# A change to a kernel

A Trainium2 kernel in raw Bass. Each change is traced through the code before it is run; then its result is given, and at the end why.

## The inputs

From the reference program:

~~~python
kernel_name = 'mk_xattn_ffn_d2_seqx_r8_87b434'
~~~

The reference program's inputs, by name, type and shape:

~~~text
x: float32 [32, 64, 512]
ctx_4096: float32 [32, 64, 512]
L0_xattn_Wq: float32 [512, 4096]
L0_xattn_bq: float32 [4096]
L0_xattn_Wkv: float32 [512, 2048]
L0_xattn_bkv: float32 [2048]
L0_xattn_Wo: float32 [4096, 512]
L0_xattn_bo: float32 [512]
L0_ffn_gate_w: float32 [512, 8]
L0_ffn_up_w: float32 [512, 1024]
L0_ffn_down_w: float32 [1024, 512]
L0_ffn_fc1_w: float32 [512, 256]
L0_ffn_fc2_w: float32 [256, 512]
L0_ffn_expert_w: float32 [256, 256]
L0_ffn_ln_gamma: float32 [512]
L0_ffn_ln_beta: float32 [512]
L1_xattn_wq: float32 [512, 512]
L1_xattn_wk: float32 [128, 512]
L1_xattn_wv: float32 [128, 512]
L1_xattn_wo: float32 [512, 512]
L1_xattn_ln_w: float32 [512]
L1_ffn_W_gate: float32 [512, 8]
L1_ffn_b_gate: float32 [8]
L1_ffn_W_e: float32 [8, 512, 512]
L1_ffn_b_e: float32 [8, 512]
~~~

## The kernel

This version passes the check below. Parts that the changes do not touch are left out, as marked.

~~~python
from contextlib import ExitStack
import concourse.bass as bass
from concourse import mybir
F32 = mybir.dt.float32
F16 = mybir.dt.float16
U32 = mybir.dt.uint32
ACT = mybir.ActivationFunctionType
ALU = mybir.AluOpType
AX = mybir.AxisListType
ds = bass.ds
P = 128
D = 512
KC = D // P
NTOK = 32 * 64
NT = NTOK // P
NC = 4
CH = NTOK // NC
TC = CH // P
BC = CH // 64
NG = 8
HG = 4
# ... lines 22 to 27 left out
UN = 1.0 / WS
UN2 = UN * UN
PS = 64.0
SC0 = UN2 * P ** -0.5
SC1 = UN2 * HD1 ** -0.5
# ... lines 33 to 36 left out
def w(eng, sem, value):
    if not (isinstance(value, int) and value <= 0):
# ... lines 39 to 41 left out
def build(nc, x, ctxT, wB, wX, biasB, bo, gam, bet, lnw, be, bg, w_split, out):
    with ExitStack() as stack:
# ... lines 44 to 47 left out
        banks = [stack.enter_context(nc.psum_tensor(f"bank{i}", [P, 512], F32))[:, :] for i in range(8)]
        banks16 = [b.bitcast(F16) for b in banks]
        X = sb("X", NT * D, F32).rearrange("p (t d) -> p t d", t=NT)
        CT = sb("CT", NC * 2 * KC * CH).rearrange("p (c s k n) -> p c s k n", c=NC, s=2, k=KC)
# ... lines 52 to 80 left out
        XT = R1.rearrange("p (c s k n) -> p c s k n", c=NC, s=2, k=KC)
        GW = 10240
# ... lines 83 to 91 left out
        oT = R4[:, 9216:13312].rearrange("p (s h n) -> p s h n", s=2, h=HG)
# ... lines 93 to 112 left out
        ks = R4[:, 6144:7168].rearrange("p (g j s d) -> p g j s d", g=NG, j=2, s=4)
        qT1 = R4[:, 7168:9216].rearrange("p (b t l) -> p b t l", b=2, t=16)
        kT1 = R4[:, 9216:10240].rearrange("p (g n) -> p g n", g=NG)
# ... lines 116 to 124 left out
        x_in = [sem(f"x_in{c}") for c in range(NC)]
# ... lines 126 to 130 left out
        id_zero, id_ready, bias_ready, bo_added = sem("id_zero"), sem("id_ready"), sem("bias_ready"), sem("bo_added")
        n_bn, n_mv, n_arg, n_ln, n_r0, n_a, n_a2, n_b, n_r = (sem("n_" + s) for s in "bn mv arg ln r0 a a2 b r".split())
        n_xn, n_hi, n_lo, n_turned, n_stored = (sem("n_" + s) for s in "xn hi lo turned stored".split())
        p_mm, p_hi, p_lo = sem("p_mm"), sem("p_hi"), sem("p_lo")
        s_mm, s_max, s_sub, s_exp, s_sum, s_rec, s_prob, s_phi, s_plo = (
            sem("s_" + s) for s in "mm max sub exp sum rec prob phi plo".split())
        t_mm, t_ev = sem("t_mm"), sem("t_ev")
        o_mm, o_hi, o_lo = sem("o_mm"), sem("o_hi"), sem("o_lo")
        y_mm, y_add = sem("y_mm"), sem("y_add")
        u_mm, u_rel, u_sq, u_hi, u_lo = (sem("u_" + s) for s in "mm rel sq hi lo".split())
        g_mm, g_top, g_sum = sem("g_mm"), sem("g_top"), sem("g_sum")
        f_mm, f_rt, f_y, f_t, f_g, f_b, f_add = (sem("f_" + s) for s in "mm rt y t g b add".split())
# ... lines 143 to 148 left out
        a_to, a_toev, a_y, a_add = (sem("a_" + s) for s in "to toev y add".split())
# ... lines 150 to 168 left out
        def _(sp):
# ... lines 170 to 176 left out
            def kp(k):
                return k[1] if isinstance(k, tuple) else k % 2
# ... lines 179 to 190 left out
            for c in range(2, NC):
# ... lines 192 to 197 left out
            def spare(k, x, conv_before):
                piece(k, wX[ds(x, 1)].rearrange("a p n -> (a p) n") if not isinstance(x, int) else wX[x], conv_before)
            def store(x, conv):
                sp.wait_ge(w_lo, conv + 1)
                dst = w_split[ds(x, 1)].rearrange("a p n -> (a p) n") if not isinstance(x, int) else w_split[x]
                sp.dma_start(dst, staged).then_inc(st_out, 16)
            spare(EX0, 0, EX0 - 1)
            with sp.Fori(0, 3) as i:
                for par in range(2):
                    for j in range(5):
                        k = 5 * par + j
                        slot, before = (None, (k + 1) % 2), i * 10 + (10 + k)
                        if j < 3:
                            a, b = cuts[j]
                            piece(slot, wB[ds(i * 2 + 2 + par, 1), :, a:b].rearrange("a p n -> (a p) n"), before)
                        else:
                            spare(slot, i * 4 + (2 * par + j - 2), before)
                        if j == 0:
                            store(i * 4 + 2 * par, before)
                        if j == 4:
                            store(i * 4 + (2 * par + 1), before)
# ... lines 219 to 223 left out
            sp.wait_ge(bo_added, NT)
# ... lines 225 to 247 left out
            sp.wait_ge(n_lo, NT + TC)
# ... lines 249 to 251 left out
            sp.wait_ge(u_mm, 12 * NC)
            expert(4)
            expert(5)
            sp.wait_ge(f_mm, 2 * NT)
            for e in (2, 3, 6, 7):
                expert(e)
            with sp.Fori(0, NT) as n:
                sp.wait_ge(x_done, n + 1)
                sp.dma_start(out[ds(n * P, P), :], X[:, ds(n, 1), :].rearrange("p a d -> p (a d)")).then_inc(out_done, 16)
            sp.wait_ge(out_done, 16 * NT)
        @block.gpsimd
        def _(pool):
# ... lines 264 to 270 left out
            def split(conv, src, hi, lo, scale=WS, row_scale=None):
# ... lines 272 to 279 left out
                g.tensor_scalar(hi, src, 1.0, 1.0, ALU.mult, ALU.mult).then_inc(w_hi, 1)
                pool.wait_ge(w_hi, conv + 1)
                g.tensor_tensor(lo, src, hi, ALU.subtract).then_inc(w_lo, 1)
# ... lines 283 to 286 left out
            def split_fine(conv, src, hi, lo, scale):
# ... lines 288 to 296 left out
                for q in cuts:
                    last = g.tensor_scalar(hi[:, q], src[:, q], 1.0, 1.0, ALU.mult, ALU.mult)
                last.then_inc(w_hi, 1)
                pool.wait_ge(w_hi, conv + 1)
                for q in cuts:
                    last = g.tensor_tensor(lo[:, q], src[:, q], hi[:, q], ALU.subtract)
# ... lines 303 to 309 left out
            def group_piece(k, slot, arrivals, par, j):
                alone(pool, raw_in[slot], arrivals * 16)
                off, n = ((0, 2048), (4096, 1024), (6144, 2048))[j]
                hi, lo = halves(R2, GW * par + off, n)
                split(k, raw[:, slot, 0:n], hi, lo)
            def add_bo(c):
                for t in range(c * TC, (c + 1) * TC):
                    pool.wait_ge(n_xn, t + 1)
                    g.tensor_tensor(X[:, t, :], X[:, t, :], bob, ALU.add).then_inc(bo_added, 1)
# ... lines 319 to 337 left out
            def spare_piece(conv, slot, arrivals, stored, row_scale=None):
                alone(pool, raw_in[slot], arrivals * 16)
                src, hi, lo = raw[:, slot, :], staged[:, 0:2048], staged[:, 2048:4096]
# ... lines 341 to 350 left out
                g.tensor_scalar(hi, src, 1.0, 1.0, ALU.mult, ALU.mult).then_inc(w_hi, 1)
                pool.wait_ge(w_hi, conv + 1)
                g.tensor_tensor(lo, src, hi, ALU.subtract).then_inc(w_lo, 1)
# ... lines 354 to 357 left out
            pool.wait_ge(n_lo, NT)
            spare_piece(EX0, EX0 % 2, EX0 // 2 - 1, None, row_scale=lnwT)
            with pool.Fori(0, 3) as i:
                for par in range(2):
                    pool.wait_ge(y_mm, i * 32 + 16 * (par + 1))
                    for j in range(5):
                        k = 5 * par + j
                        conv, slot, arrivals = i * 10 + (11 + k), (k + 1) % 2, i * 5 + ((11 + k) // 2 - 1)
                        if j < 3:
                            group_piece(conv, slot, arrivals, par, j)
                        else:
                            spare_piece(conv, slot, arrivals, i * 4 + (2 * par + j - 2))
# ... lines 370 to 372 left out
            pool.wait_ge(u_mm, 12 * NC)
            pool.wait_ge(g_mm, NC)
            g.memset(ks[:, :, :, 3, :], 0.0).then_inc(z_ready, 1)
            g.memset(qs[:, :, 3, :], 0.0).then_inc(z_ready, 1)
            pool.wait_ge(f_mm, 2 * NT)
            pool.wait_ge(n_lo, 2 * NT + 1)
# ... lines 379 to 381 left out
            def add_experts(n):
                for e in range(1, NE):
# ... lines 384 to 386 left out
                    g.tensor_tensor(acc, acc, tmp[:, e % 2, :], ALU.add).then_inc(e_acc, 1)
                pool.wait_ge(e_acc, n * (NE - 1) + NE - 1)
                xt = X[:, ds(n, 1), :].rearrange("p a d -> p (a d)")
                g.tensor_tensor(xt, xt, acc, ALU.add).then_inc(x_done, 1)
            add_experts(0)
            with pool.Fori(1, NT) as n:
                add_experts(n)
        def newton(dve, s, k, n, sem_r0, sem_a, sem_a2, sem_b, sem_r):
# ... lines 395 to 400 left out
            nc.vector.tensor_scalar(a_, b_, -0.5, 1.5, ALU.mult, ALU.add).then_inc(sem_b, 1)
# ... lines 402 to 416 left out
        def chunk_var(dve, c):
# ... lines 418 to 421 left out
            nc.vector.tensor_scalar(croot[:, 0:TC], cmv[:, :, 1], EPS, None, ALU.add).then_inc(n_arg, 1)
# ... lines 423 to 426 left out
        def chunk_xn(dve, n, t, xt, buf):
            if t >= 2:
                dve.wait_ge(n_lo, n - 1)
            nc.vector.tensor_scalar(buf[:, t % 2, :], xt, cmv[:, t, 0:1], croot[:, 5 * TC + t:5 * TC + t + 1],
                                    ALU.subtract, ALU.mult).then_inc(n_xn, 1)
        def tile_lo(dve, n, par, src, turned=None):
            dve.wait_ge(n_hi, n + 1)
            w(dve, n_turned, n - 1 if turned is None else turned)
            nc.vector.tensor_tensor(xs[:, par, 1, :], src, xs[:, par, 0, :], ALU.subtract).then_inc(n_lo, 1)
        def tile_hi(act, n, par, src, turned=None):
            act.wait_ge(n_xn, n + 1)
            w(act, n_turned, n - 1 if turned is None else turned)
            nc.scalar.activation(xs[:, par, 0, :], src, ACT.Copy).then_inc(n_hi, 1)
        def tile_turn(pe, n, par, bank, stored):
            pe.wait_ge(n_lo, n + 1)
            w(pe, n_stored, stored)
            for sk in range(2 * KC):
                last = pe.transpose(banks16[bank][:, sk * P:(sk + 1) * P],
                                    xs[:, par, sk // KC, (sk % KC) * P:(sk % KC + 1) * P], ident)
# ... lines 446 to 450 left out
        def norm_stats(dve, n, par, xt, rms=False):
            s = stat[:, 16 * par:16 * par + 16]
            nc.vector.bn_stats(s[:, 0:6], xt).then_inc(n_bn, 1)
# ... lines 454 to 456 left out
            nc.vector.tensor_scalar(s[:, 8:9], s[:, 7:8], 1.0 + EPS if rms else 1.0, EPS * EPS if rms else EPS,
                                    ALU.mult, ALU.add).then_inc(n_arg, 1)
        def norm_root(act, n, par):
            root(act, stat[:, 16 * par + 8:16 * par + 14], 1, n - 24, n_arg, n_ln, n_r0)
        def norm_apply(dve, n, par, xt, buf):
            s = stat[:, 16 * par:16 * par + 16]
            newton(dve, s[:, 8:14], 1, n - 24, n_r0, n_a, n_a2, n_b, n_r)
            nc.vector.tensor_scalar(buf, xt, s[:, 6:7], s[:, 13:14], ALU.subtract, ALU.mult).then_inc(n_xn, 1)
        def attn_stat(n):
            return n * 2 + 30 if not isinstance(n, int) or n > 1 else 32 + n
        def ffn_stat(n):
            return n * 2 + 35 if not isinstance(n, int) or n < NT - 2 else 48 + n
        def attn_turn(n):
            return n * 2 + 31 if not isinstance(n, int) or n > 0 else 32
        def ffn_turn(n):
            return n * 2 + 34 if not isinstance(n, int) or n < NT - 1 else 63
        def n_is_first(n):
            return isinstance(n, int) and n == 0
        def has(n, back):
            return not isinstance(n, int) or 0 <= n - back < NT
        def x_tile(n):
            return X[:, n, :] if isinstance(n, int) else X[:, ds(n, 1), :].rearrange("p a d -> p (a d)")
        @block.tensor
        def _(pe):
            pe.wait_ge(id_ready, 1)
            def group3(dst, pairs, incs, last_needs=None):
                m = len(pairs) * len(PASSES)
                k = 0
                for a, b in pairs:
                    if k == m - len(PASSES) and last_needs is not None:
                        pe.wait_ge(*last_needs)
                    for sa, sb_ in PASSES:
                        last = pe.matmul(dst, a(sa), b(sb_), start=(k == 0), stop=(k == m - 1))
                        k += 1
                if incs is not None:
                    last.then_inc(incs, 1)
                return last
            def b_proj(s, c, par, j, place=None):
                n = s * 6 + (j if place is None else place)
                w(pe, p_lo, n - 1)
                if isinstance(s, int) and 0 < s < NC and j == 4:
                    pe.wait_ge(w_lo, s + 4)
                if j < 5:
                    W_ = WBq[par] if j < 4 else WBkv[par]
                    src = XT if j < 4 else CT
                    cols = slice(j * P, (j + 1) * P) if j < 4 else slice(0, P)
                    group3(banks[j % 2], [(lambda p, k=k: W_[:, p, k, cols], lambda p, k=k: src[:, c, p, k, :])
                                          for k in range(KC)], p_mm)
                else:
                    for t in range(TC):
                        last = group3(banks[1][:, t * P:(t + 1) * P],
                                      [(lambda p, k=k: CT[:, c, p, k, t * P:(t + 1) * P],
                                        lambda p, k=k: WBkv[par][:, p, k, P:2 * P]) for k in range(KC)], None)
                    last.then_inc(p_mm, 1)
            def b_scores(s, hf):
                for blk in range(8):
                    b, hp = 4 * hf + blk // 2, blk % 2
                    last = group3(banks[2 + hf][:, blk * 64:(blk + 1) * 64],
                                  [(lambda p: qT[:, p, b, 2 * hp:2 * hp + 2, :].rearrange("p h l -> p (h l)"),
                                    lambda p: kT[:, p, b * 64:(b + 1) * 64])], None)
                last.then_inc(s_mm, 1)
            def b_turn(s, hf):
                pe.wait_ge(s_plo, s * 2 + hf + 1)
                for blk in range(8):
                    last = pe.transpose(banks16[4 + hf][:, blk * P:(blk + 1) * P],
                                        PPb[:, 8 * hf + blk].rearrange("p s m -> p (s m)"), ident)
                last.then_inc(t_mm, 1)
            def b_pv(s, jb):
                pe.wait_ge(t_ev, s * 2 + jb // 2 + 1)
                if jb == 0:
# ... lines 527 to 532 stand in the diff
                    for p in range(2):
                        last = pe.matmul(out_v[:, :, bb, :], V[:, b, p, :],
# ... lines 535 to 544 stand in the diff
                if kind == UP:
                    pe.wait_ge(u_rel, c * 8 + m + 1)
                else:
                    pe.wait_ge(u_lo, c * 12 + q + 1)
            def ffn_job(c, q):
                kind, m = JOBS[q]
                if q >= 2:
                    bank_read(c, q - 2)
                if isinstance(c, int) and c == 0 and kind != UP:
                    pe.wait_ge(*((fc1_in, 16) if kind == FC1 else (ex_in, 32)))
                wt, src, n = {UP: (Wup, T1, KC), FC1: (Wfc1, T1, KC), EX: (Wex, xlT, 2)}[kind]
                if q == 5:
                    for t in range(TC):
                        mm = group3(banks[5][:, t * NE:(t + 1) * NE],
                                    [(lambda p, k=k: T1[:, p, k, t * P:(t + 1) * P],
                                      lambda p, k=k: Wg0[:, p, k, :]) for k in range(KC)], None)
                    mm.then_inc(g_mm, 1)
                    pe.wait_ge(u_lo, c * 12 + 4)
                group3(banks[q % 2], [(lambda p, k=k: wt[:, p, k, m * P:(m + 1) * P], lambda p, k=k: src[:, p, k, :])
                                      for k in range(n)], u_mm)
            def b_step(s, c, par, last, norm=None, split=None):
                def turn(t):
                    if norm is not None:
                        tile_turn(pe, norm + t, t % 2, 2 + t % 2, norm + t - 1)
# ... lines 569 to 578 stand in the diff
                    b_pv(s, 1)
                    turn(0)
                    turn(1)
                    b_pv(s, 2)
                    b_pv(s, 3)
                    b_out(s, par, 0)
                    b_out(s, par, 1)
                    turn(2)
                    turn(3)
                    b_out(s, par, 2)
                    b_out(s, par, 3)
                    pe.wait_ge(n_stored, norm + TC)
                    return
                def proj(j):
# ... lines 593 to 615 stand in the diff
            pe.wait_ge(ctx_lo, 1)
            pe.wait_ge(z_ready, 1)
            for place, j in enumerate(FIRST):
                if place == 2:
                    for t in range(TC):
                        tile_turn(pe, t, t % 2, 2 + t % 2, t - 1)
                    pe.wait_ge(n_stored, TC)
                    pe.wait_ge(w0_lo, 2)
                if place == 4:
                    pe.wait_ge(w0_lo, 3)
                b_proj(0, 0, 0, j, place)
                if place >= 4:
                    for t in (0, 1) if place == 4 else (2, 3):
                        tile_turn(pe, TC + t, t % 2, 2 + t % 2, TC + t - 1)
            pe.wait_ge(n_stored, 2 * TC)
            for s in range(NC):
                b_step(s, s, 0, False, (s + 2) * TC if s < 2 else None, conv_of_group(1, 2) + 1 if s == NC - 1 else None)
            with pe.Fori(0, 3) as i:
                for k in range(8):
                    split = i * 10 + (conv_of_group(2 + k // NC, 2) + 1) if k % NC == NC - 1 else None
                    b_step(i * 8 + (NC + k), k % NC, 1 - k // NC, False, None, split)
            for s in range(28, 32):
                b_step(s, s % NC, 1, s == 31, NT if s == 31 else None)
            def ffn_chunk(c, last):
                for q in range(12):
                    ffn_job(c, q)
                for t in range(TC):
                    if t >= 2:
                        pe.wait_ge(f_y, c * TC + t - 1)
                    bd, bf = (6, 7) if t % 2 == 0 else (2, 3)
                    tt = slice(t * P, (t + 1) * P)
                    if t == 0 and isinstance(c, int):
                        pe.wait_ge(dn_in, 32)
                        pe.wait_ge(fc2_in, 16)
                    if t == 0:
                        pe.wait_ge(u_lo, c * 12 + 11)
                    group3(banks[bd], [(lambda p, k=k: hT[:, p, k, tt], lambda p, k=k: Wdn[:, p, k, :])
                                       for k in range(INT // P)], f_mm, (u_lo, c * 12 + 12) if t == 0 else None)
                    group3(banks[bf], [(lambda p, k=k: eoT[:, p, k, tt], lambda p, k=k: Wfc2[:, p, k, :])
                                       for k in range(2)], f_mm)
                    n = c * TC + NT + TC
                    if last and t == 0:
                        tile_turn(pe, 32, 0, 4, 32)
                    elif not last and t < 2:
                        for u in (2 * t, 2 * t + 1):
                            tile_turn(pe, n + u, u % 2, 4 + u % 2, n + (u - 1))
                if not last:
                    pe.wait_ge(n_stored, n + TC)
            pe.wait_ge(up_in, 32)
            ffn_chunk(0, False)
            with pe.Fori(1, NC - 1) as c:
                ffn_chunk(c, False)
            ffn_chunk(NC - 1, True)
            def project(n, ctx_t, tt):
                pe.wait_ge(n_stored, attn_turn(n) + 1)
                group3(banks[0], [(lambda p, k=k: tt[:, p, k, :], lambda p, k=k: Wq1[:, p, k, :]) for k in range(KC)], a_q)
                group3(banks[1][:, 0:256], [(lambda p, k=k: ctx_t(p, k), lambda p, k=k: Wkv1[:, p, k, :])
# ... lines 673 to 680 left out
            def turn_k(n):
                pe.wait_ge(a_kdup, n + 1)
                for g in range(NG):
# ... lines 684 to 709 left out
            def weigh_v(n, b):
# ... lines 711 to 713 left out
                for blk in range(16):
                    g = blk % NG
# ... lines 716 to 727 left out
            def output(n):
                pe.wait_ge(a_toev, n + 1)
                group3(banks[0], [(lambda p, qu=qu: oT1[:, 2 * p + qu // 2, qu % 2, :], lambda p, qu=qu: Wo1[:, p, qu, :])
                                  for qu in range(4)], a_y)
            def gate(n, tt):
                pe.wait_ge(n_stored, ffn_turn(n) + 1)
                group3(banks[7][:, 0:NE], [(lambda p, k=k: tt[:, p, k, :], lambda p, k=k: Wg1[:, p, k, :])
                                           for k in range(KC)], r_mm)
            def expert(n, e, tt):
                if isinstance(n, int) and n == 0:
                    pe.wait_ge(we_in[e], 16)
                if not (isinstance(n, int) and n == 0 and e < 2):
                    pe.wait_ge(e_bias, n * NE + e - 1 if e > 0 else n * NE)
                group3(banks[2 + e % 2], [(lambda p, k=k: tt[:, p, k, :], lambda p, k=k: We[e][:, p, k, :])
# ... lines 742 to 806 left out
            for n in range(NT - 2, NT):
                attn_step(n, n % 2, ctx_tile(n + 1) if n < NT - 1 else None)
            n = NT - 1
# ... lines 810 to 816 left out
        def _(act):
# ... lines 818 to 828 left out
            def bias_col(g, a):
                return biases[:, ds(g + a, 1)] if not isinstance(g, int) else biases[:, g + a:g + a + 1]
            def proj_hi(s, g, j, place=None):
                alone(act, p_mm, s * 6 + (j if place is None else place) + 1)
                if j < 4:
                    sc.activation(qT[:, 0, :, j, :], banks[j % 2].rearrange("p (b l) -> p b l", l=64), ACT.Identity, bias=bias_col(g * HG, j)).then_inc(p_hi, 1)
                elif j == 4:
                    sc.activation(kT[:, 0, :], banks[0], ACT.Identity, bias=bias_col(g, 32)).then_inc(p_hi, 1)
                else:
                    v = banks[1].rearrange("p (t d) -> p t d", t=TC)
                    for odd in range(2):
                        for half in range(2):
                            last = sc.activation(V[64 * half:64 * half + 64, odd:BC:2, 0, :],
                                                 v[64 * odd:64 * odd + 64], ACT.Copy, scale=UN)
                    last.then_inc(p_hi, 1)
            def o_part(s, g, jb):
                alone(act, o_mm, s * 4 + jb + 1)
                sc.activation(oT[:, 0, :, jb * P:(jb + 1) * P], banks[6 + jb % 2].rearrange("p (h n) -> p h n", h=HG), ACT.Identity,
                              bias=bias_col(g, 40)).then_inc(o_hi, 1)
            def b_step(s, g, gn, last, norm=None):
                def proj(j):
                    if not last:
                        proj_hi(s + 1, gn, j)
                def hi(t):
                    if norm is not None:
                        tile_hi(act, norm + t, t % 2, xnB[:, t % 2, :])
                def turned_x(t):
                    if norm is not None and norm < NT:
                        x_turned(norm + t, t)
                    elif norm is not None:
                        tile_store(act, norm + t, 2 + t % 2, T1[:, :, :, t * P:(t + 1) * P].rearrange("p s k n -> p (s k) n"))
                def exp(hf):
                    act.wait_ge(s_sub, s * 2 + hf + 1)
                    e = Eb[:, 8 * hf:8 * hf + 8, :]
                    sc.activation(e, e, ACT.Exp, scale=SC0).then_inc(s_exp, 1)
                def phi(hf):
                    act.wait_ge(s_prob, s * 2 + hf + 1)
                    sc.activation(PPb[:, 8 * hf:8 * hf + 8, 0, :], Eb[:, 8 * hf:8 * hf + 8, :], ACT.Copy).then_inc(s_phi, 1)
                def turned(hf):
                    act.wait_ge(t_mm, s * 2 + hf + 1)
                    sc.activation(PTb[:, hf * 1024:(hf + 1) * 1024], banks16[4 + hf], ACT.Copy).then_inc(t_ev, 1)
                if last:
                    chunk_root(act, norm // TC)
                    exp(0)
                    exp(1)
                    phi(0)
                    phi(1)
                    turned(0)
                    turned(1)
                    hi(0)
                    hi(1)
                    o_part(s, g, 0)
                    o_part(s, g, 1)
                    turned_x(0)
                    turned_x(1)
                    o_part(s, g, 2)
                    o_part(s, g, 3)
                    hi(2)
                    hi(3)
                    turned_x(2)
                    turned_x(3)
# ... lines 890 to 898 stand in the diff
                turned(1)
                if norm is not None:
                    chunk_root(act, norm // TC)
                proj(3)
# ... lines 903 to 917 stand in the diff
                cols = slice(256 * h, 256 * h + 256)
                w0_part(WBq[0][:, 0, :, cols], raw_q0.rearrange("p (k n) -> p k n", k=KC)[:, :, cols])
            tile_hi(act, 0, 0, xnB[:, 0, :])
            tile_hi(act, 1, 1, xnB[:, 1, :])
            act.wait_ge(q0_in, 16)
            q0_half(0)
            act.wait_ge(bias_ready, 1)
            proj_hi(0, 0, 4, 0)
            x_turned(0, 0)
            tile_hi(act, 2, 0, xnB[:, 0, :])
            x_turned(1, 1)
            tile_hi(act, 3, 1, xnB[:, 1, :])
            q0_half(1)
            x_turned(2, 2)
            x_turned(3, 3)
            proj_hi(0, 0, 5, 1)
            chunk_root(act, 1)
            proj_hi(0, 0, 0, 2)
            tile_hi(act, 4, 0, xnB[:, 0, :])
            tile_hi(act, 5, 1, xnB[:, 1, :])
            proj_hi(0, 0, 1, 3)
            x_turned(4, 0)
            tile_hi(act, 6, 0, xnB[:, 0, :])
            x_turned(5, 1)
            tile_hi(act, 7, 1, xnB[:, 1, :])
            proj_hi(0, 0, 2, 4)
            proj_hi(0, 0, 3, 5)
            x_turned(6, 2)
            x_turned(7, 3)
            for s in range(NC):
                b_step(s, 0, (s + 1) // NC, False, (s + 2) * TC if s < 2 else None)
            with act.Fori(0, 3) as i:
                for k in range(8):
                    b_step(i * 8 + (NC + k), i * 2 + (1 + k // NC), i * 2 + (1 + (k + 1) // NC), False)
            for s in range(28, 32):
                b_step(s, s // NC, (s + 1) // NC, s == 31, NT if s == 31 else None)
            act.wait_ge(y_mm, NG * NC * TC)
            def y_root(n):
                root(act, ystat[:, 8:14], 1, n, y_arg, y_ln, y_r0)
            def ffn_chunk(c, last):
                for q, (kind, m) in enumerate(JOBS):
                    act.wait_ge(u_mm, c * 12 + q + 1)
                    if kind == UP:
                        sc.activation(rel[:, m % 2, :], banks[q % 2], ACT.Relu, scale=UN).then_inc(u_rel, 1)
                        act.wait_ge(u_sq, c * 8 + m + 1)
                        sc.activation(hT[:, 0, m, :], h32, ACT.Copy).then_inc(u_hi, 1)
                    else:
                        dst = (xlT if kind == FC1 else eoT)[:, 0, m, :]
                        sc.activation(dst, banks[q % 2], ACT.Copy, scale=UN).then_inc(u_hi, 1)
                    if q == 0:
                        if not (isinstance(c, int) and c == 0):
                            y_root(c * TC - 1)
                    if q == 10:
                        if last:
                            norm_root(act, 32, 0)
                        else:
                            chunk_root(act, c + 5)
                n = c * TC + NT + TC
# ... lines 976 to 996 left out
            with act.Fori(1, NC - 1) as c:
                ffn_chunk(c, False)
            ffn_chunk(NC - 1, True)
# ... lines 1000 to 1008 left out
            def project_hi(n):
# ... lines 1010 to 1014 left out
                k = banks[1][:, 0:P].rearrange("p (g d) -> p g d", g=NG)
# ... lines 1016 to 1047 left out
            def attn_step(n, buf):
                one, two, more = has(n, 1), has(n, 2), has(n, -1)
                exponentials(n, 0)
                if n_is_first(n):
                    y_root(NT - 1)
# ... lines 1053 to 1106 left out
            for n in range(NT - 2, NT):
                attn_step(n, n % 2)
            n = NT - 1
# ... lines 1110 to 1115 left out
        def _(dve):
# ... lines 1117 to 1121 left out
            def w0_rest(n, dst, src, hi):
                dve.wait_ge(w0_hi, n)
                v.scalar_tensor_tensor(out=dst, in0=src, scalar=WS, in1=hi, op0=ALU.mult, op1=ALU.subtract).then_inc(w0_lo, 1)
# ... lines 1125 to 1144 left out
            def bias_col(g, a):
                return biases[:, ds(g + a, 1)] if not isinstance(g, int) else biases[:, g + a:g + a + 1]
            def lo(dst, src, bias, hi, done):
                v.scalar_tensor_tensor(out=dst, in0=src, scalar=bias, in1=hi, op0=ALU.add, op1=ALU.subtract).then_inc(done, 1)
            def proj_lo(s, g, j, place=None):
                dve.wait_ge(p_hi, s * 6 + (j if place is None else place) + 1)
                if j < 4:
                    lo(qT[:, 1, :, j, :], banks[j % 2].rearrange("p (b l) -> p b l", l=64), bias_col(g * HG, j), qT[:, 0, :, j, :], p_lo)
                elif j == 4:
                    lo(kT[:, 1, :], banks[0], bias_col(g, 32), kT[:, 0, :], p_lo)
                else:
                    vv = banks[1].rearrange("p (t d) -> p t d", t=TC)
                    for odd in range(2):
                        h = slice(64 * odd, 64 * odd + 64)
                        last = v.scalar_tensor_tensor(out=V[0:64, odd:BC:2, 1, :], in0=vv[h], scalar=UN,
                                                      in1=V[h, odd:BC:2, 0, :], op0=ALU.mult, op1=ALU.subtract)
                    last.then_inc(p_lo, 1)
            def b_step(s, c, g, gn, last, norm=None):
                first = None if norm is None else norm % NT
                def stats():
                    if isinstance(s, int) and s == NG * NC - 2:
                        chunk_stats(dve, NC, x_tile)
                    elif norm is not None:
                        if norm < NT:
                            dve.wait_ge(x_in[norm // TC], 16)
                        chunk_stats(dve, norm // TC, lambda t: x_tile(first + t))
                def xnorm(t):
                    if norm is not None:
                        xn_of(norm + t, t, x_tile(first + t))
                def xlo(t):
                    if norm is not None:
                        lo_of(norm + t, t)
                def proj(j):
                    if not last:
                        proj_lo(s + 1, gn, j)
                def blocks(hf):
                    return slice(8 * hf, 8 * hf + 8)
                def wide(cols):
                    return cols.unsqueeze(2).to_broadcast([P, 8, 64])
                def shift(hf):
                    n = s * 2 + hf + 1
                    S = banks[2 + hf].rearrange("p (k m) -> p k m", m=64)
                    dve.wait_ge(s_mm, n)
                    v.tensor_reduce(smx[:, blocks(hf)], S, AX.X, ALU.max).then_inc(s_max, 1)
                    dve.wait_ge(s_max, n)
                    v.tensor_tensor(Eb[:, blocks(hf), :], S, wide(smx[:, blocks(hf)]), ALU.subtract).then_inc(s_sub, 1)
                def prob(hf):
                    n = s * 2 + hf + 1
                    sums, recs = smx[:, 16 + 8 * hf:24 + 8 * hf], smx[:, 32 + 8 * hf:40 + 8 * hf]
                    dve.wait_ge(s_exp, n)
                    v.tensor_reduce(sums, Eb[:, blocks(hf), :], AX.X, ALU.add).then_inc(s_sum, 1)
                    dve.wait_ge(s_sum, n)
                    v.reciprocal(recs, sums).then_inc(s_rec, 1)
                    dve.wait_ge(s_rec, n)
                    v.scalar_tensor_tensor(out=Eb[:, blocks(hf), :], in0=Eb[:, blocks(hf), :], scalar=PS,
                                           in1=wide(recs), op0=ALU.mult, op1=ALU.mult).then_inc(s_prob, 1)
                def plo(hf):
                    dve.wait_ge(s_phi, s * 2 + hf + 1)
                    v.tensor_tensor(PPb[:, blocks(hf), 1, :], Eb[:, blocks(hf), :], PPb[:, blocks(hf), 0, :],
                                    ALU.subtract).then_inc(s_plo, 1)
                def olo(jb):
                    dve.wait_ge(o_hi, s * 4 + jb + 1)
                    cols = slice(jb * P, (jb + 1) * P)
                    lo(oT[:, 1, :, cols], banks[6 + jb % 2].rearrange("p (h n) -> p h n", h=HG), bias_col(g, 40),
# ... lines 1209 to 1216 stand in the diff
                if last:
                    shift(0)
                    add(s - 1, c - 1, 0)
                    shift(1)
                    prob(0)
                    add(s - 1, c - 1, 1)
                    prob(1)
                    plo(0)
                    plo(1)
                    add(s - 1, c - 1, 2)
                    add(s - 1, c - 1, 3)
                    chunk_newton(dve, norm // TC)
                    dve.wait_ge(st_out, 16 * NX)
                    xnorm(0)
                    xnorm(1)
                    xlo(0)
                    xlo(1)
                    olo(0)
                    olo(1)
                    xnorm(2)
                    xnorm(3)
                    olo(2)
                    olo(3)
                    add(s, c, 0)
                    xlo(2)
                    xlo(3)
# ... lines 1243 to 1260 stand in the diff
                    chunk_newton(dve, norm // TC)
                xnorm(0)
# ... lines 1263 to 1283 stand in the diff
            proj_lo(0, 0, 5, 1)
            dve.wait_ge(x_in[1], 16)
            chunk_stats(dve, 1, lambda t: x_tile(TC + t))
            proj_lo(0, 0, 0, 2)
            chunk_newton(dve, 1)
            xn_of(4, 0, x_tile(4))
            xn_of(5, 1, x_tile(5))
            proj_lo(0, 0, 1, 3)
            lo_of(4, 0)
            lo_of(5, 1)
            xn_of(6, 2, x_tile(6))
            xn_of(7, 3, x_tile(7))
            proj_lo(0, 0, 2, 4)
            lo_of(6, 2)
            lo_of(7, 3)
            proj_lo(0, 0, 3, 5)
            for s in range(NC):
                b_step(s, s, 0, (s + 1) // NC, False, (s + 2) * TC if s < 2 else None)
            with dve.Fori(0, 3) as i:
                for k in range(8):
                    b_step(i * 8 + (NC + k), k % NC, i * 2 + (1 + k // NC), i * 2 + (1 + (k + 1) // NC), False)
            for s in range(28, 32):
                b_step(s, s % NC, s // NC, (s + 1) // NC, s == 31, NT if s == 31 else None)
            dve.wait_ge(y_add, 128)
            dve.wait_ge(gb_in, 32)
            def y_stats(n):
                dve.wait_ge(f_y, n + 1)
                v.bn_stats(ystat[:, 0:6], yn).then_inc(y_bn, 1)
                alone(dve, y_bn, n + 1)
                v.bn_aggr(ystat[:, 6:8], ystat[:, 0:6]).then_inc(y_mv, 1)
                dve.wait_ge(y_mv, n + 1)
                v.tensor_scalar(ystat[:, 8:9], ystat[:, 7:8], EPS, None, ALU.add).then_inc(y_arg, 1)
            def y_norm(n):
                newton(dve, ystat[:, 8:14], 1, n, y_r0, y_a, y_a2, y_b, y_r)
                v.tensor_scalar(yn, yn, ystat[:, 6:7], ystat[:, 13:14], ALU.subtract, ALU.mult).then_inc(f_t, 1)
                dve.wait_ge(f_t, n + 1)
                v.tensor_tensor(yn, yn, gamb, ALU.mult).then_inc(f_g, 1)
            def y_add_to_x(n):
                dve.wait_ge(f_g, n + 1)
                v.tensor_tensor(yn, yn, betb, ALU.add).then_inc(f_b, 1)
                dve.wait_ge(f_b, n + 1)
                v.tensor_tensor(x_tile(n), x_tile(n), yn, ALU.add).then_inc(f_add, 1)
            def ffn_chunk(c, last):
                first = isinstance(c, int) and c == 0
                for q, (kind, m) in enumerate(JOBS):
                    if q in (1, 4, 5) and not first:
                        {1: y_stats, 4: y_norm, 5: y_add_to_x}[q](c * TC - 1)
                    if 7 <= q < 11 and not last:
                        v.bn_stats(cbn[:, q - 7, :], x_tile(c * TC + TC + (q - 7))).then_inc(n_bn, 1)
                    if q == 11:
                        if last:
                            norm_stats(dve, 32, 0, x_tile(0), True)
                        else:
                            chunk_var(dve, c + 5)
                    if q == 9:
                        alone(dve, g_mm, c + 1)
                        for t in range(TC):
# ... lines 1341 to 1343 left out
                        for t in range(TC):
                            mm = v.tensor_scalar(rsum[:, t:t + 1], m8[:, t * NE:t * NE + 1],
                                                 m8[:, t * NE + 1:t * NE + 2], UN2, ALU.add, ALU.mult)
# ... lines 1347 to 1360 left out
                m = c * TC + NT + TC
                def xnorm(t):
                    chunk_xn(dve, m + t, t, x_tile(c * TC + TC + t), rel)
                def xlo(t):
                    tile_lo(dve, m + t, t % 2, rel[:, t % 2, :])
# ... lines 1366 to 1368 left out
                else:
                    chunk_newton(dve, c + 5)
                    xnorm(0)
                    xnorm(1)
                    xlo(0)
                    xlo(1)
                    xnorm(2)
                dve.wait_ge(g_sum, c + 1)
                for t in range(TC):
# ... lines 1378 to 1382 left out
                    v.scalar_tensor_tensor(out=yn, in0=banks[bd], scalar=UN, in1=h32, op0=ALU.mult, op1=ALU.add).then_inc(f_y, 1)
# ... lines 1384 to 1386 left out
                    if t == 0 and not last:
                        xlo(2)
                        xnorm(3)
                        xlo(3)
# ... lines 1391 to 1393 left out
            with dve.Fori(1, NC - 1) as c:
                ffn_chunk(c, False)
            ffn_chunk(NC - 1, True)
            def mask_of(n):
                dve.wait_ge(r_mm, n + 1)
                v.scalar_tensor_tensor(out=lgt, in0=banks[7][:, 0:NE], scalar=UN, in1=bgb,
                                       op0=ALU.mult, op1=ALU.add).then_inc(r_lg, 1)
# ... lines 1401 to 1412 left out
                v.tensor_tensor(msk[:, 16:24], msk[:, 0:8], msk[:, 8:16], ALU.add).then_inc(r_mask, 1)
            def expert(n, e):
# ... lines 1415 to 1417 left out
                elif e > 2:
# ... lines 1419 to 1421 left out
                v.scalar_tensor_tensor(out=tmp[:, e % 2, :], in0=banks[2 + e % 2], scalar=UN, in1=beb[:, e, :],
                                       op0=ALU.mult, op1=ALU.add).then_inc(e_bias, 1)
# ... lines 1424 to 1427 left out
            def kv_lo(n):
                dve.wait_ge(a_kvhi, n + 1)
                v.tensor_tensor(ks[:, :, 0, 2, :], banks[1][:, 0:P].rearrange("p (g d) -> p g d", g=NG),
# ... lines 1431 to 1450 left out
            def row_sums(n, b):
                dve.wait_ge(b_exp, n * 2 + b + 1)
                v.tensor_reduce(smx[:, 16:32], E1, AX.X, ALU.add).then_inc(b_sum, 1)
# ... lines 1454 to 1468 left out
            def attn_step(n):
                one, two, more = has(n, 1), has(n, 2), has(n, -1)
                less_max(n, 0)
                if n_is_first(n):
                    y_stats(NT - 1)
# ... lines 1474 to 1485 left out
                if n_is_first(n):
                    y_norm(NT - 1)
# ... lines 1488 to 1496 left out
                if n_is_first(n):
                    y_add_to_x(NT - 1)
# ... lines 1499 to 1519 left out
                xt = x_tile(n)
                v.scalar_tensor_tensor(out=xt, in0=banks[0], scalar=UN2, in1=xt, op0=ALU.mult, op1=ALU.add).then_inc(a_add, 1)
                alone(dve, a_add, n + 1)
                norm_stats(dve, ffn_stat(n), 0, xt, False)
                if one:
                    expert(n - 1, 4)
                norm_apply(dve, ffn_stat(n), 0, xt, yn)
# ... lines 1527 to 1533 left out
            with dve.Fori(2, NT - 2) as n:
                attn_step(n)
            attn_step(NT - 2)
            attn_step(NT - 1)
            ffn_lo(NT - 1)
            for e in (5, 6, 7):
                expert(NT - 2, e)
            mask_of(NT - 1)
            for e in range(NE):
                expert(NT - 1, e)
def kernel(**inputs):
# ... lines 1545 to 1551 left out
    ctxT = np.stack([rows(ctx[c * CH:(c + 1) * CH].T, KC) for c in range(NC)])
    Wq, Wkv, Wo = a["L0_xattn_Wq"], a["L0_xattn_Wkv"], a["L0_xattn_Wo"]
    wB = np.stack([np.concatenate([
        rows(Wq[:, g * 512:(g + 1) * 512], KC),
        rows(np.concatenate([Wkv[:, g * P:(g + 1) * P], Wkv[:, 1024 + g * P:1024 + (g + 1) * P]], 1), KC),
        rows(Wo[g * 512:(g + 1) * 512], HG)], 1) for g in range(NG)])
    biasB = np.concatenate([a["L0_xattn_bq"].reshape(32, P).T, a["L0_xattn_bkv"].reshape(16, P).T], 1)
    wo1 = a["L1_xattn_wo"].T.reshape(NG, 2, 2, HD1, D)
# ... lines 1560 to 1583 left out
~~~

## The check

Each version is built for the chip and then run in the instruction-level simulator with its race detector on. The run must end, and the outputs must be finite and agree with the reference within bounds. A version can fail by a data race, a semaphore race, a deadlock, NaN or inf, wrong values, a read of memory that it has not written, or a refusal by the build. The simulator fills memory that was never written with NaN and refuses most reads of bytes that still belong to an earlier tile.

## Change 1, to the kernel above

~~~diff
--- before.py
+++ after.py
@@ -527,6 +527,8 @@
                     pe.wait_ge(p_lo, s * 6 + 6)
                 if jb >= 2:
                     pe.wait_ge(o_lo, s * 4 + jb - 1)
+                elif not (isinstance(s, int) and s == 0):
+                    pe.wait_ge(y_add, s * 4 + jb - 1)
                 out_v = banks[6 + jb % 2].rearrange("p (h b l) -> p h b l", h=HG, b=2)
                 for bb in range(2):
                     b = 2 * jb + bb
@@ -535,10 +537,10 @@
                                          PTb[:, b * 256:(b + 1) * 256], start=(p == 0), stop=(p == 1))
                 last.then_inc(o_mm, 1)
             def b_out(s, par, t):
-                pe.wait_ge(o_lo, s * 4 + t + 1)
+                pe.wait_ge(o_lo, s * 4 + (3 if t == 0 else 4))
                 if t >= 2:
                     pe.wait_ge(y_add, s * 4 + t - 1)
-                group3(banks[4 + t % 2], [(lambda p, h=h: oT[:, p, h, t * P:(t + 1) * P],
+                group3(banks[6 + t % 2], [(lambda p, h=h: oT[:, p, h, t * P:(t + 1) * P],
                                            lambda p, h=h: WBo[par][:, p, h, :]) for h in range(HG)], y_mm)
             def bank_read(c, q):
                 kind, m = JOBS[q]
@@ -569,10 +571,12 @@
                 pe.wait_ge(p_lo, 6 if isinstance(s, int) and s == 0 else s * 6 + 5)
                 b_scores(s, 0)
                 b_scores(s, 1)
+                def out(t):
+                    if not (isinstance(s, int) and s == 0):
+                        b_out(s - 1, par if c > 0 else 1 - par, t)
                 if last:
                     for t in range(TC):
-                        b_out(s - 1, par, t)
-                    pe.wait_ge(y_add, s * 4)
+                        out(t)
                     b_turn(s, 0)
                     b_turn(s, 1)
                     b_pv(s, 0)
@@ -593,23 +597,26 @@
                     b_proj(s + 1, (c + 1) % NC, par if c < NC - 1 else 1 - par, j)
                 if split is not None:
                     pe.wait_ge(w_lo, split)
-                for j in range(3):
-                    proj(j)
+                out(0)
+                out(1)
+                proj(0)
+                out(2)
+                out(3)
+                proj(1)
+                proj(2)
                 b_turn(s, 0)
                 b_turn(s, 1)
                 proj(3)
                 b_pv(s, 0)
                 b_pv(s, 1)
+                turn(0)
+                turn(1)
                 proj(4)
                 b_pv(s, 2)
                 b_pv(s, 3)
                 proj(5)
-                for t in range(TC):
-                    if not (isinstance(s, int) and s == NG * NC - 2):
-                        b_out(s, par, t)
-                    if t % 2 == 0:
-                        turn(t)
-                        turn(t + 1)
+                turn(2)
+                turn(3)
                 if norm is not None:
                     pe.wait_ge(n_stored, norm + TC)
             pe.wait_ge(w0_lo, 1)
@@ -890,9 +897,9 @@
                     return
                 exp(0)
                 exp(1)
-                proj(0)
                 phi(0)
                 phi(1)
+                proj(0)
                 proj(1)
                 proj(2)
                 turned(0)
@@ -903,15 +910,15 @@
                 o_part(s, g, 0)
                 o_part(s, g, 1)
                 hi(0)
+                hi(1)
                 proj(4)
-                hi(1)
+                turned_x(0)
+                turned_x(1)
+                hi(2)
+                hi(3)
                 o_part(s, g, 2)
                 o_part(s, g, 3)
                 proj(5)
-                turned_x(0)
-                hi(2)
-                turned_x(1)
-                hi(3)
                 turned_x(2)
                 turned_x(3)
             def q0_half(h):
@@ -1209,8 +1216,10 @@
                        oT[:, 0, :, cols], o_lo)
                 def add(s, c, t):
                     dve.wait_ge(y_mm, s * 4 + t + 1)
-                    if isinstance(s, int) and s < NC:
-                        dve.wait_ge(bo_added, s * TC + t + 1)
+                    if t == 0 and isinstance(s, int) and s < NC:
+                        dve.wait_ge(bo_added, (s + 1) * TC)
+                    elif t == 0 and c == NC - 1:
+                        dve.wait_ge(bo_added, NT)
                     xt = x_tile(c * TC + t)
                     v.scalar_tensor_tensor(out=xt, in0=banks[4 + t % 2], scalar=UN2, in1=xt,
                                            op0=ALU.mult, op1=ALU.add).then_inc(y_add, 1)
@@ -1243,18 +1252,22 @@
                     for t in range(1, TC):
                         add(s, c, t)
                     return
-                    for t in range(TC):
-                        add(s, c, t)
-                    return
+                def add_last(t):
+                    if not (isinstance(s, int) and s == 0):
+                        add(s - 1, (c - 1) % NC, t)
                 shift(0)
                 shift(1)
                 prob(0)
-                proj(0)
+                add_last(0)
                 prob(1)
+                add_last(1)
                 plo(0)
                 plo(1)
+                proj(0)
+                add_last(2)
+                add_last(3)
+                stats()
                 proj(1)
-                stats()
                 proj(2)
                 proj(3)
                 if norm is not None:
@@ -1263,21 +1276,16 @@
                 xnorm(1)
                 olo(0)
                 olo(1)
-                proj(4)
                 xlo(0)
                 xlo(1)
+                proj(4)
+                xnorm(2)
+                xnorm(3)
                 olo(2)
                 olo(3)
+                xlo(2)
+                xlo(3)
                 proj(5)
-                xnorm(2)
-                for t in range(TC):
-                    if not (isinstance(s, int) and s == NG * NC - 2):
-                        add(s, c, t)
-                    if t == 0:
-                        xlo(2)
-                    if t == 1:
-                        xnorm(3)
-                        xlo(3)
             dve.wait_ge(bias_ready, 1)
             proj_lo(0, 0, 4, 0)
             q0_rest(1)
~~~

### Trace

1. Hunks in order.
- `b_pv`: for jb 0 and 1, adds a wait `y_add >= s*4+jb-1` before the writes to banks 6 and 7.
- `b_out`: the `o_lo` wait becomes s*4+3 or s*4+4, and the output bank changes from `4 + t % 2` to `6 + t % 2`.
- PE `b_step`: outs of step s-1 now run inside step s, before `b_turn`. The last step drops `y_add >= s*4`.
- PE turns are spread around `proj(4)` and `proj(5)`.
- ACT: `proj(0)` comes after `phi`, and `hi`, `turned_x` and `o_part` are reordered.
- - DVE `add`: the `bo_added` wait is taken at most once per step, at t=0. The context line still has `in0=banks[4 + t % 2]`.
- DVE `b_step`: adds of step s-1 are interleaved with `prob`, `plo` and `proj`, and dead code is removed.

2. Where does y go, and who reads it? The writer is `group3(banks[6 + t % 2], ..., y_mm)`. The reader is `dve.wait_ge(y_mm, s * 4 + t + 1)` and then `v.scalar_tensor_tensor(out=xt, in0=banks[4 + t % 2], scalar=UN2, in1=xt, ...)`. For s=0, t=0, PE puts y in bank 6 and DVE adds bank 4 to X. Bank 4 at that point holds what `b_turn(0, 0)` wrote through `banks16[4]`, which is fp16 transposed probabilities. Taken as fp32 these are finite but meaningless. So X is wrong from the first add, whatever the schedule. The comparison comes only at the end of the run, so the accesses to banks 4 and 5 need an ordering check.

3. Writers of banks 4 and 5 in a middle trip, s=1. `b_turn(1, 0)` transposes into bank 4 after `s_plo >= 3`. `b_turn(1, 1)` uses bank 5 after `s_plo >= 4`. DVE program order in step 1 is shift, shift, prob(0), add(0,0,0), prob(1), add(0,0,1), plo(0), plo(1), proj(0), add(0,0,2), add(0,0,3), stats, proj(1). Adds 0 and 1 precede plo(0), whose increment takes `s_plo` to 3, so those two reads are ordered before the transposes. Adds 2 and 3 come after both `s_plo` increments.

4. Does another PE wait cover adds 2 and 3 before `b_turn(1, 0)`? PE runs out(0), out(1), proj(0), out(2), out(3), proj(1), proj(2), b_turn.
- out(2) waits `y_add >= 1` and out(3) waits `y_add >= 2`, which cover adds 0 and 1 only.
- proj(1) has n=13 and waits `p_lo >= 12`. proj(2) has n=14 and waits `p_lo >= 13`. `p_lo` 13 is posted by DVE proj(0) of step 2's data, which stands before add(0,0,2).
- proj(3), waiting `p_lo >= 14`, would cover add 3, because DVE proj(1) follows it. But it is issued after both turns.
- The new `y_add >= 3` in `b_pv(1, 0)` is also after the turns.
- `split` is None at s=1. The `w_lo` wait appears only for j == 4.
No chain runs from add(0,0,2)'s read of bank 4 to the transpose write of bank 4, nor from add(0,0,3) to bank 5.

5. Could the order go the other way, with the turns before the adds? add(0,0,2) waits `y_mm >= 3`, posted by out(2), which precedes the turns. So neither order is enforced. The Trainium skill's PSUM page says TensorE against VectorE on one bank and quadrant at the same time is a collision, and that it must be guarded by semaphore per bank. Timing usually leaves two projection groups between them, but that is not an ordering. ACT's `turned(0)` reads bank 4 after `t_mm`, also unordered with the DVE add.

6. The last step, s=31: the outs of step 30, then `b_turn(31, 0)` on `s_plo >= 63`. DVE there does plo(0), plo(1), then add 2 and add 3. The removed `pe.wait_ge(y_add, s * 4)` was the wait that would have ordered these. The same pair is exposed again.

7. Are banks 6 and 7 themselves sound? out(0) of step s-1 waits `o_lo >= (s-1)*4+3`, so olo(2) has finished reading bank 6. out(1) waits for count 4, so bank 7 is free. `b_pv(s, 0)` waits `y_add >= 4s-1` and `b_pv(s, 1)` waits 4s; these counts fit a y in banks 6 and 7, had the add read there. As written nothing reads the y.

8. Deadlock in the new order? The norm part with s=0 and n=8: DVE xnorm(0), xnorm(1), olo(0), olo(1), xlo(0), xlo(1), proj(4). ACT is o_part 0 and 1, hi 0 and 1, proj(4), turned_x 0 and 1, hi 2 and 3, o_part 2 and 3. PE is b_pv 0 and 1, turn 0 and 1, proj(4), b_pv 2 and 3, proj(5), turn 2 and 3. xlo(0) needs hi(0), which needs xnorm(0) and earlier turns. turn(0) needs xlo(0). hi(2) needs xnorm(2), which follows DVE proj(4). That needs only ACT proj(4), which is earlier. turned_x needs turn 0 and 1, before PE proj(4). No cycle.

9. Weights and bias. Pool's group pieces wait `y_mm` 16, reached when step 3's outs run in step 4. PE's first wait on that conversion is the split at s=7, so no cycle. At s=4, c=0, `1 - par` gives par 0, group 0's `WBo`. `bo_added >= 4` at add(0,0,0) needs chunk 0's `n_xn`, done in the prologue. add(3,3,0) needs 16, and the `xnorm` of chunk 3 ran in step 1. These close. oT is rewritten by `o_part(s)` after `o_mm` of `b_pv(s)`, which PE issues after all outs of s-1. That is safe too, since MATMULs complete in program order.

10. Weighing. Two faults follow from the one bank mismatch. X is certainly wrong, but that would show only when outputs are compared. The DVE reads of banks 4 and 5 in adds 2 and 3 are unordered with the PE transposes from step 1 on every schedule, and the race detector meets them during the run. The forecast is a data race on PSUM bank 4 between `add(0, 0, 2)` and `b_turn(1, 0)`. Wrong values would be the result if the detector let it through.

Verdict before the run: it fails with a data race (chance of passing: 2 in 100).

### Result

The version failed with a data race.

~~~text
PsumBankConflict: PSUM bank conflict (core 0): PE WRITE(bank4) and the earlier DVE READ(bank4) both use PSUM bank 4, partitions 0-31, and nothing orders them: the earlier instruction is DVE instruction #113 and engine PE is only synchronized with DVE instructions through #112.
Prior Instruction I-11950 : DVE TensorScalarPtr wait:S[y_mm]>=3 out=[dt.float32@X_set+1024:[[8192, 128], [1, 512]]] in=[dt.float32@bank4_set:[[512, 128], [1, 512]], 0.000244140625, dt.float32@X_set+1024:[[8192, 128], [1, 512]]] op0=AluOpType.mult reverse0=False op1=AluOpType.add reverse1=False apply_transpose=False is_tensor_scalar_addr=False is_scalar_tensor_tensor=True is_tensor_tensor_scan=False negate_second_output=False  update:S[y_add]++1
Current Instruction I-1299 :  PE Matmult wait:S[s_plo]>=3 out=[dt.float16@bank4_set:[[1024, 128], [1, 128]]] in=[dt.float16@ident_set:[[128, 128], [1, 128]], dt.float16@AW_set+2048:[[10240, 128], [1, 128]]] start_tensor_calc=True stop_tensor_calc=True is_transpose=True tile_size=(128, 128) tile_position=(0, 0) 
~~~

## Trying a fix

Steps 2 to 4 found it: DVE #113, waiting `y_mm` >= 3, is `add(0, 0, 2)` still reading bank 4; the transpose waiting `s_plo` >= 3 is `b_turn(1, 0)`, and PE is synchronized through #112. The repair must make `add` read banks 6 and 7.

~~~diff
--- before.py
+++ after.py
@@ -1222,5 +1222,5 @@
                         dve.wait_ge(bo_added, NT)
                     xt = x_tile(c * TC + t)
-                    v.scalar_tensor_tensor(out=xt, in0=banks[4 + t % 2], scalar=UN2, in1=xt,
+                    v.scalar_tensor_tensor(out=xt, in0=banks[6 + t % 2], scalar=UN2, in1=xt,
                                            op0=ALU.mult, op1=ALU.add).then_inc(y_add, 1)
                 if last:
~~~

The adds leave banks 4 and 5 to the transposes and read what `b_out` wrote. In banks 6 and 7, `b_out` waits for `olo` 2 and 3, outs 2 and 3 for adds 0 and 1, and `b_pv` for adds 2 and 3 through the new `y_add` counts. The FFN reuses these banks after `u_lo`, which follows the last adds. The remaining risk is a hidden fault in the reordered steps or in left-out lines; the printed counts close. Chance of passing: 93 in 100.

The patched version passed the check.

The run confirms that with one operand mended the reordered kernel meets the check in the simulator; it was not run on a chip. The patch cures the fault: `add` takes the product that `b_out` wrote, with no wait added and nothing of the change given up. No other printed reader needs mending. That `u_lo` follows the last adds rests on left-out DVE lines, and no run tested a reordered hunk alone.

## Why change 1 failed

The deciding rule is that accesses by two engines to one PSUM bank and the same 32-partition quadrant need an order. The Trainium skill's PSUM page calls an overlap there a collision that raises an error and can corrupt reads. Before the change, a normal step's adds came ahead of the next step's `plo`, and the last step had `pe.wait_ge(y_add, s * 4)`. On a chip the add would take the wrong bank even without overlap, so a chip is harmed (not run).

The trace in hindsight. The forecast was right. Steps 3 and 4 decided it and hold: step 3 named the right pair, and the counts of step 4, `p_lo >= 13` and `y_add >= 2`, both stop short of `add(0,0,2)`.

Step 9 closes `bo_added` and the weight pieces, though the calls of `add_bo` and the body of `conv_of_group` are left out. Step 5's "Timing usually leaves two projection groups between them" is a guess that nothing rests on.

In the simulator, the patched run bears out step 8 on deadlock and the counts of step 7 for banks 6 and 7. The wrong operand of step 2 and the last-step pair of step 6 are gone from it, since its adds no longer touch banks 4 and 5.

To carry over. When a change moves a matmul's output to other PSUM banks, check that every reader moved with it. When it also moves the reader later in its queue, check that the next access by another engine to the same bank and quadrant is still ordered after that read completes, directly or through a chain of waits.
